# First version of a message-passing GNN layer in raw Bass: layernorm, node projection, edge gather, one-hot aggregation, node update

A Trainium2 kernel in raw Bass, reviewed for correctness before it was run.

## The reference

~~~python
import numpy as np
import jax
import jax.numpy as jnp
def _softmax(x, axis=-1):
    return jax.nn.softmax(x, axis=axis)
def _gelu(x):
    return jax.nn.gelu(x, approximate=True)
def _silu(x):
    return jax.nn.silu(x)
def _sigmoid(x):
    return jax.nn.sigmoid(x)
def _layernorm(x, axis=-1, eps=1e-05):
    m = jnp.mean(x, axis=axis, keepdims=True)
    v = jnp.var(x, axis=axis, keepdims=True)
    return (x - m) / jnp.sqrt(v + eps)
def _scatter_add(tgt, idx, src, axis=0):
    return tgt.at[idx].add(src)
def _segment_sum(src, seg, n):
    return jax.ops.segment_sum(src, seg, n)
kernel_name = 'mk_gnn_preln_d1_gnn_r32_bc9a25'
def setup_inputs(seed: int=0):
    np.random.seed(seed)
    _w = jnp.asarray
    def _rec_inputs():
        import jax
        import jax.numpy as jnp
        _gk = jax.random.key(seed)
        x = -0.0005121 + 1.001 * jax.random.normal(jax.random.fold_in(_gk, 1), (3125, 64), jnp.float32)
        _s = jax.random.randint(jax.random.fold_in(_gk, 2), (25000,), 0, 3125, jnp.int32)
        _d = jax.random.randint(jax.random.fold_in(_gk, 3), (25000,), 0, 3125, jnp.int32)
        _loop = jnp.arange(3125, dtype=jnp.int32)
        src = jnp.concatenate([_s, _d, _loop])
        dst = jnp.concatenate([_d, _s, _loop])
        _o = jnp.argsort(dst, stable=True)
        src = src[_o]
        dst = dst[_o]
        edge_attr_64 = 0.000189758 + 1.00013 * jax.random.normal(jax.random.fold_in(_gk, 12), (53125, 64), jnp.float32)
        return (x, src, dst, edge_attr_64)
    x, src, dst, edge_attr_64 = _rec_inputs()
    def _L0_gnn_setup():
        import jax, jax.numpy as jnp
        import numpy as np
        N_NODES = 50000
        N_EDGES = 25000
        IN_NODE = 64
        IN_EDGE = 64
        HIDDEN = 128
        OUT_NODE = 64
        def _linear_params(key, fan_in, fan_out):
            k1, k2 = jax.random.split(key)
            bound = 1.0 / np.sqrt(fan_in)
            W = jax.random.uniform(k1, (fan_out, fan_in), jnp.float32, -bound, bound)
            b = jax.random.uniform(k2, (fan_out,), jnp.float32, -bound, bound)
            return (W, b)
        key = jax.random.key(seed)
        ks = jax.random.split(key, 10)
        src_node_features = jax.random.normal(ks[0], (N_NODES, IN_NODE), jnp.float32)
        edge_index = jax.random.randint(ks[1], (2, N_EDGES), 0, N_NODES, dtype=jnp.int32).astype(jnp.int64)
        edge_attr = jax.random.normal(ks[2], (N_EDGES, IN_EDGE), jnp.float32)
        u = jax.random.normal(ks[3], (1, 16), jnp.float32)
        batch = jnp.zeros((N_NODES,), jnp.int64)
        W1a, b1a = _linear_params(ks[4], IN_NODE + IN_EDGE, HIDDEN)
        W1b, b1b = _linear_params(ks[5], HIDDEN, OUT_NODE)
        W2a, b2a = _linear_params(ks[6], IN_NODE + OUT_NODE, HIDDEN)
        W2b, b2b = _linear_params(ks[7], HIDDEN, OUT_NODE)
        Wr, br = _linear_params(ks[8], OUT_NODE + IN_NODE, OUT_NODE)
        return {'src_node_features': src_node_features, 'edge_index': edge_index, 'edge_attr': edge_attr, 'u': u, 'batch': batch, 'W1a': W1a, 'b1a': b1a, 'W1b': W1b, 'b1b': b1b, 'W2a': W2a, 'b2a': b2a, 'W2b': W2b, 'b2b': b2b, 'Wr': Wr, 'br': br}
    _L0_gnn_all = _L0_gnn_setup()
    _L0_gnn_in = {k: v for k, v in _L0_gnn_all.items() if k in ('u', 'W1a', 'b1a', 'W1b', 'b1b', 'W2a', 'b2a', 'W2b', 'b2b', 'Wr', 'br')}
    del _L0_gnn_all
    return {'x': x, 'src': src, 'dst': dst, 'edge_attr_64': edge_attr_64, 'L0_gnn_u': _L0_gnn_in['u'], 'L0_gnn_W1a': _L0_gnn_in['W1a'], 'L0_gnn_b1a': _L0_gnn_in['b1a'], 'L0_gnn_W1b': _L0_gnn_in['W1b'], 'L0_gnn_b1b': _L0_gnn_in['b1b'], 'L0_gnn_W2a': _L0_gnn_in['W2a'], 'L0_gnn_b2a': _L0_gnn_in['b2a'], 'L0_gnn_W2b': _L0_gnn_in['W2b'], 'L0_gnn_b2b': _L0_gnn_in['b2b'], 'L0_gnn_Wr': _L0_gnn_in['Wr'], 'L0_gnn_br': _L0_gnn_in['br']}
def reference(x, src, dst, edge_attr_64, L0_gnn_u, L0_gnn_W1a, L0_gnn_b1a, L0_gnn_W1b, L0_gnn_b1b, L0_gnn_W2a, L0_gnn_b2a, L0_gnn_W2b, L0_gnn_b2b, L0_gnn_Wr, L0_gnn_br):
    import jax
    import jax.numpy as jnp
    def _L0_gnn_ref(src_node_features, edge_index, edge_attr, u, batch, W1a, b1a, W1b, b1b, W2a, b2a, W2b, b2b, Wr, br):
        import jax, jax.numpy as jnp
        import numpy as np
        N_NODES = 50000
        N_EDGES = 25000
        IN_NODE = 64
        IN_EDGE = 64
        HIDDEN = 128
        OUT_NODE = 64
        def _linear_params(key, fan_in, fan_out):
            k1, k2 = jax.random.split(key)
            bound = 1.0 / np.sqrt(fan_in)
            W = jax.random.uniform(k1, (fan_out, fan_in), jnp.float32, -bound, bound)
            b = jax.random.uniform(k2, (fan_out,), jnp.float32, -bound, bound)
            return (W, b)
        n_nodes = src_node_features.shape[0]
        row, col = (edge_index[0], edge_index[1])
        msg = jnp.concatenate([src_node_features[col], edge_attr], axis=1)
        h = jax.nn.relu(msg @ W1a.T + b1a)
        h = h @ W1b.T + b1b
        sums = jax.ops.segment_sum(h, row, num_segments=n_nodes)
        counts = jax.ops.segment_sum(jnp.ones((h.shape[0],), h.dtype), row, num_segments=n_nodes)
        agg = sums / jnp.maximum(counts, 1.0)[:, None]
        z = jnp.concatenate([src_node_features, agg], axis=1)
        z = jax.nn.relu(z @ W2a.T + b2a)
        z = z @ W2b.T + b2b
        out = jnp.concatenate([z, src_node_features], axis=1) @ Wr.T + br
        return out
    edge_index = jnp.stack([src, dst])
    batch0 = jnp.zeros((3125,), jnp.int32)
    h = jnp.maximum(_layernorm(x, axis=-1), 0.0)
    x = x + _L0_gnn_ref(h, edge_index, edge_attr_64, L0_gnn_u, batch0, L0_gnn_W1a, L0_gnn_b1a, L0_gnn_W1b, L0_gnn_b1b, L0_gnn_W2a, L0_gnn_b2a, L0_gnn_W2b, L0_gnn_b2b, L0_gnn_Wr, L0_gnn_br)
    return x
_drawn_inputs = setup_inputs
def setup_inputs(seed=0):
    import zlib
    import numpy as np
    out = dict(_drawn_inputs(seed))
    spreads = {}
    factors = {'edge_attr_64': 8.0,
     'L0_gnn_W1a': 8.0,
     'L0_gnn_b1a': 31.231,
     'L0_gnn_W1b': 8.0,
     'L0_gnn_b1b': 60.644,
     'L0_gnn_b2a': 28.118,
     'L0_gnn_b2b': 11.325,
     'L0_gnn_br': 4.42}
    for name, (base, spread) in spreads.items():
        noise = np.random.default_rng([zlib.crc32(name.encode()), seed]).standard_normal(out[name].shape)
        drawn = base * np.exp(spread * noise) if base else spread * noise
        out[name] = jnp.asarray(drawn.astype(out[name].dtype))
    for name, factor in factors.items():
        out[name] = (out[name] * factor).astype(out[name].dtype)
    return out
~~~

## The kernel

A first version; none has passed the check yet.

The kernel normalises the nodes, projects them once through the node half of W1a, and stores that table in DRAM. It then walks 52 groups of 1024 edges, gathering projected rows by `dst`, adding the edge half and applying the two-layer message. Messages are summed per `src` in four PSUM banks by one-hot matmuls. A marked extra column carries the counts, and the mean, the second MLP and the residual follow with hand-placed semaphores.

~~~python
import concourse.bass as bass
from concourse import mybir
from contextlib import ExitStack
def gnn_layer(nc, x, src, dst, edge_attr, W1a, b1a, W1b, b1b, W2a, b2a, W2b, b2b, Wr, br, out):
    f32, i32 = mybir.dt.float32, mybir.dt.int32
    ALU, ACT, AX = mybir.AluOpType, mybir.ActivationFunctionType, mybir.AxisListType
    N, D = x.shape
    E = src.shape[0]
    HID = W1a.shape[0]
    NB = 25
    BN = N // NB
    K = 8
    GE = 128 * K
    NG = (E + GE - 1) // GE
    LAST = E - (NG - 1) * GE
    LP, LR = LAST // K, LAST % K
    MW = D + 1
    PER_BANK = 7
    NBANK = (NB + PER_BANK - 1) // PER_BANK
    EPS = 1e-5
    with ExitStack() as ctx:
        def sb(name, shape, dt=f32):
            return ctx.enter_context(nc.sbuf_tensor(name, shape, dt))
        def ps(name, shape, dt=f32):
            return ctx.enter_context(nc.psum_tensor(name, shape, dt))
        def sem(name):
            return ctx.enter_context(nc.semaphore(name))
        ident = sb("ident", [128, 128])
        ones_row = sb("ones_row", [1, 128])
        node_row = sb("node_row", [128, NB * BN])
        rec_mark = sb("rec_mark", [128, 1])
        w1a_in = sb("w1a_in", [HID, 2 * D])
        w1b_in = sb("w1b_in", [D, HID])
        w2a_in = sb("w2a_in", [HID, 2 * D])
        w2b_in = sb("w2b_in", [D, HID])
        wr_in = sb("wr_in", [D, 2 * D])
        w1aT = sb("w1aT", [2 * D, HID])
        weT = sb("weT", [D, HID])
        w1bT = sb("w1bT", [HID, D])
        w2aT = sb("w2aT", [2 * D, HID])
        w2bT = sb("w2bT", [HID, D])
        wrzT = sb("wrzT", [D, D])
        wrhT = sb("wrhT", [D, D])
        b1a_row = sb("b1a_row", [1, HID])
        b1b_row = sb("b1b_row", [1, D])
        br_row = sb("br_row", [1, D])
        b1b_all = sb("b1b_all", [128, D])
        br_all = sb("br_all", [128, D])
        b2a_col = sb("b2a_col", [HID, 1])
        b2b_col = sb("b2b_col", [D, 1])
        xs = sb("xs", [BN, NB, D])
        h_agg = sb("h_agg", [BN, NB, 2 * D])
        xc = sb("xc", [BN, NB, D])
        xsq = sb("xsq", [BN, NB, D])
        stat = sb("stat", [BN, 4, NB])
        hT = sb("hT", [D, NB, BN])
        proj = sb("proj", [BN, 2, HID])
        sums = sb("sums", [BN, NB, MW])
        cnt = sb("cnt", [BN, 3, NB])
        catT = sb("catT", [2 * D, 2, BN])
        z1T = sb("z1T", [HID, BN])
        zT = sb("zT", [D, BN])
        ot = sb("ot", [BN, NB, D])
        proj_dram = nc.dram_tensor("proj_dram", (N, HID), f32, kind="Internal").ap()
        idx_i = sb("idx_i", [NG, 2, GE], i32)
        idx_f = sb("idx_f", [NG, 2, GE])
        srcL = sb("srcL", [128, NG, K])
        dstL = sb("dstL", [128, NG, K], i32)
        srcq = sb("srcq", [128, NG, K])
        mark = sb("mark", [128, NG, K])
        ea = sb("ea", [128, 2, K, D])
        dst_now = sb("dst_now", [128, K], i32)
        pg = sb("pg", [128, K, HID])
        eaT = sb("eaT", [D, 128])
        rT = sb("rT", [HID, 128])
        msg = sb("msg", [128, MW])
        onehot = sb("onehot", [128, NB, BN])
        acc = ps("acc", [128, NBANK, 512])
        pA = ps("pA", [128, 512])
        pB = ps("pB", [128, 512])
        pC = ps("pC", [128, 512])
        pD = ps("pD", [128, 512])
        def acc_of(b):
            c = (b % PER_BANK) * MW
            return acc[0:BN, b // PER_BANK, c:c + MW]
        s_w = sem("weights_loaded")
        s_x = sem("x_loaded")
        s_idx = sem("indices_loaded")
        s_pad = sem("pads_set")
        s_id = sem("identity_made")
        s_iota = sem("node_row_made")
        s_v = sem("vector_step")
        s_a = sem("scalar_step")
        s_tr = sem("pe_transposed")
        s_ev = sem("vector_evacuated")
        s_proj = sem("projection_made")
        s_pe_ev = sem("projection_evacuated")
        s_pst = sem("projection_stored")
        s_ea = [sem("edges_loaded_0"), sem("edges_loaded_1")]
        s_stage = sem("indices_staged")
        s_g = [sem(f"rows_gathered_{k}") for k in range(K)]
        s_eT = sem("edges_transposed")
        s_eTe = sem("edges_T_evacuated")
        s_h = sem("hidden_made")
        s_r = sem("hidden_relu")
        s_m = sem("message_made")
        s_me = sem("message_evacuated")
        s_used = sem("tile_accumulated")
        s_sum = sem("sums_evacuated")
        s_cat = sem("mean_made")
        s_ct = sem("cat_transposed")
        s_cte = sem("cat_evacuated")
        s_z1 = sem("z1_made")
        s_z1e = sem("z1_relu")
        s_z = sem("z_made")
        s_ze = sem("z_biased")
        s_o = sem("out_made")
        s_oe = sem("out_added")
        s_out = sem("out_stored")
        NW = 12
        block = ctx.enter_context(nc.Block())
        @block.sync
        def _(sp):
            sp.wait_ge(s_pad, 1)
            for n, a in enumerate((src, dst)):
                sp.dma_start(idx_i[0:NG - 1, n, :], a[0:(NG - 1) * GE].rearrange("(g e) -> g e", e=GE)).then_inc(s_idx, 16)
                sp.dma_start(idx_i[NG - 1:NG, n, 0:LAST], a[(NG - 1) * GE:E].rearrange("(g e) -> g e", g=1)).then_inc(s_idx, 16)
            sp.dma_start(xs[:], x.rearrange("(b p) f -> p b f", p=BN)).then_inc(s_x, 16)
            for t, a in ((w1a_in, W1a), (w1b_in, W1b), (w2a_in, W2a), (w2b_in, W2b), (wr_in, Wr)):
                sp.dma_start(t[:], a).then_inc(s_w, 16)
            for t, a in ((b1a_row, b1a), (b1b_row, b1b), (br_row, br)):
                sp.dma_start(t[:], a.rearrange("(o n) -> o n", o=1)).then_inc(s_w, 16)
            for t, a in ((b1b_all, b1b), (br_all, br)):
                sp.dma_start(t[:], a.rearrange("(o n) -> o n", o=1).to_broadcast((128, D))).then_inc(s_w, 16)
            for t, a in ((b2a_col, b2a), (b2b_col, b2b)):
                sp.dma_start(t[:], a.rearrange("(n o) -> n o", o=1)).then_inc(s_w, 16)
            for b in range(NB):
                sp.wait_ge(s_pe_ev, b + 1)
                sp.dma_start(proj_dram[b * BN:(b + 1) * BN, :], proj[:, b % 2, :]).then_inc(s_pst, 16)
            for g in range(2):
                sp.dma_start(ea[:, g, :, :], edge_attr[g * GE:(g + 1) * GE, :].rearrange("(p k) f -> p k f", k=K)).then_inc(s_ea[g], 16)
            def load(g, slot):
                sp.wait_ge(s_used, g * K - K)
                sp.dma_start(ea[:, slot, :, :], edge_attr[bass.ds(g * GE, GE), :].rearrange("(p k) f -> p k f", k=K)).then_inc(s_ea[slot], 16)
            with sp.Fori(1, NG // 2 - 1) as i:
                load(i * 2, 0)
                load(i * 2 + 1, 1)
            load(NG - 2, 0)
            sp.wait_ge(s_used, (NG - 2) * K)
            g0 = (NG - 1) * GE
            sp.dma_start(ea[0:LP, 1, :, :], edge_attr[g0:g0 + LP * K, :].rearrange("(p k) f -> p k f", k=K)).then_inc(s_ea[1], 16)
            sp.dma_start(ea[LP:LP + 1, 1, 0:LR, :], edge_attr[g0 + LP * K:E, :].rearrange("(p k) f -> p k f", k=LR)).then_inc(s_ea[1], 16)
            sp.wait_ge(s_oe, NB)
            sp.dma_start(out.rearrange("(b p) f -> p b f", p=BN), ot[:]).then_inc(s_out, 16)
            sp.wait_ge(s_out, 16)
        @block.gpsimd
        def _(pool):
            nc.gpsimd.memset(idx_i[:, 0, :], NB * BN)
            nc.gpsimd.memset(idx_i[:, 1, :], N - 1).then_inc(s_pad, 1)
            nc.gpsimd.memset(ident[:], 0.0).then_inc(s_id, 1)
            pool.wait_ge(s_id, 1)
            nc.gpsimd.affine_select(out=ident[:], in_=ident[:], compare_op=ALU.not_equal, fill=1.0, base=0,
                                    pattern=[[-1, 128]], channel_multiplier=1).then_inc(s_id, 1)
            nc.gpsimd.iota(node_row[:], pattern=[[1, NB * BN]], base=0, channel_multiplier=0,
                           allow_small_or_imprecise_dtypes=True).then_inc(s_iota, 1)
            nc.gpsimd.iota(rec_mark[:], pattern=[[0, 1]], base=1, channel_multiplier=1,
                           allow_small_or_imprecise_dtypes=True).then_inc(s_iota, 1)
            nc.gpsimd.memset(ones_row[:], 1.0).then_inc(s_iota, 1)
            pool.wait_ge(s_pst, 16 * NB)
            with pool.Fori(0, NG) as g:
                pool.wait_ge(s_stage, g + 1)
                for k in range(K):
                    pool.indirect_dma_start(out=pg[:, k, :], out_offset=None, in_=proj_dram,
                                            in_offset=bass.IndirectOffsetOnAxis(ap=dst_now[:, k:k + 1], axis=0)
                                            ).then_inc(s_g[k], 16)
        @block.vector
        def _(dve):
            done = [0]
            def link(ins):
                done[0] += 1
                ins.then_inc(s_v, 1)
                dve.wait_ge(s_v, done[0])
            V = nc.vector
            dve.wait_ge(s_x, 16)
            bc = (BN, NB, D)
            link(V.tensor_reduce(stat[:, 0, :], xs[:], axis=AX.X, op=ALU.add))
            link(V.tensor_scalar(stat[:, 0, :], stat[:, 0, :], 1.0 / D, None, ALU.mult))
            link(V.tensor_tensor(xc[:], xs[:], stat[:, 0, :].unsqueeze(2).to_broadcast(bc), ALU.subtract))
            link(V.tensor_tensor(xsq[:], xc[:], xc[:], ALU.mult))
            link(V.tensor_reduce(stat[:, 1, :], xsq[:], axis=AX.X, op=ALU.add))
            link(V.tensor_scalar(stat[:, 1, :], stat[:, 1, :], 1.0 / D, EPS, ALU.mult, ALU.add))
            dve.wait_ge(s_a, 1)
            link(V.reciprocal(stat[:, 3, :], stat[:, 2, :]))
            link(V.tensor_tensor(xc[:], xc[:], stat[:, 3, :].unsqueeze(2).to_broadcast(bc), ALU.mult))
            link(V.tensor_scalar(h_agg[:, :, 0:D], xc[:], 0.0, None, ALU.max))
            dve.wait_ge(s_idx, 64)
            link(V.tensor_copy(idx_f[:], idx_i[:]))
            for n, (dst_t, src_p) in enumerate(((w1aT, pA[0:2 * D, 0:HID]), (weT, pB[0:D, 0:HID]), (w1bT, pC[0:HID, 0:D]),
                                                (w2aT, pD[0:2 * D, 0:HID]), (w2bT, pA[0:HID, 0:D]), (wrzT, pB[0:D, 0:D]),
                                                (wrhT, pC[0:D, 0:D]))):
                dve.wait_ge(s_tr, n + 1)
                V.tensor_copy(dst_t[:], src_p).then_inc(s_ev, 1)
            n = 7
            for k in range(K):
                for m, dst_t in enumerate((srcL, dstL)):
                    dve.wait_ge(s_tr, n + 1)
                    V.tensor_copy(dst_t[:, :, k], (pA, pB)[m][:, 0:NG]).then_inc(s_ev, 1)
                    n += 1
            for b in range(NB):
                dve.wait_ge(s_tr, n + 1)
                V.tensor_copy(hT[:, b, :], (pC, pD)[b % 2][0:D, 0:BN]).then_inc(s_ev, 1)
                n += 1
            dve.wait_ge(s_ev, n)
            MAGIC = 1.5 * 2 ** 23
            link(V.tensor_scalar(srcq[:], srcL[:], 1.0 / BN, 0.5 / BN - 0.5, ALU.mult, ALU.add))
            link(V.tensor_scalar(srcq[:], srcq[:], MAGIC, -MAGIC, ALU.add, ALU.add))
            link(V.scalar_tensor_tensor(mark[:], srcq[:], -float(BN), srcL[:], ALU.mult, ALU.add))
            link(V.tensor_scalar(mark[:], mark[:], 1.0, None, ALU.add))
            dve.wait_ge(s_iota, 2)
            link(V.reciprocal(rec_mark[:], rec_mark[:]))
            for b in range(NB):
                dve.wait_ge(s_proj, b + 1)
                if b >= 2:
                    dve.wait_ge(s_pst, 16 * (b - 1))
                V.tensor_copy(proj[:, b % 2, :], (pA, pB)[b % 2][0:BN, 0:HID]).then_inc(s_pe_ev, 1)
            with dve.Fori(0, NG) as g:
                with dve.If(g > 0):
                    for k in range(K):
                        dve.wait_ge(s_g[k], g * 16)
                V.tensor_copy(dst_now[:], dstL[:, bass.ds(g, 1), :].rearrange("p a k -> p (a k)")).then_inc(s_stage, 1)
                for k in range(K):
                    dve.wait_ge(s_eT, g * K + k + 1)
                    V.tensor_copy(eaT[:], pA[0:D, 0:128]).then_inc(s_eTe, 1)
                    if k == 0:
                        with dve.If(g > 0):
                            dve.wait_ge(s_used, g * K)
                    else:
                        dve.wait_ge(s_used, g * K + k)
                    V.tensor_scalar(onehot[:].rearrange("p b n -> p (b n)"), node_row[:],
                                    srcL[:, bass.ds(g, 1), k], None, ALU.is_equal)
                    V.tensor_copy(msg[:, D:MW], mark[:, bass.ds(g, 1), k])
                    dve.wait_ge(s_m, g * K + k + 1)
                    V.tensor_tensor(msg[:, 0:D], pC[:, 0:D], b1b_all[:], ALU.add).then_inc(s_me, 1)
            dve.wait_ge(s_used, NG * K)
            for b in range(NB):
                ins = V.tensor_copy(sums[:, b, :], acc_of(b))
            link(ins)
            link(V.tensor_scalar(cnt[:, 0, :], sums[:, :, D], rec_mark[0:BN, :], 1.0, ALU.mult, ALU.max))
            link(V.reciprocal(cnt[:, 1, :], cnt[:, 0, :]))
            V.tensor_tensor(h_agg[:, :, D:2 * D], sums[:, :, 0:D], cnt[:, 1, :].unsqueeze(2).to_broadcast(bc),
                            ALU.mult).then_inc(s_cat, 1)
            for b in range(NB):
                dve.wait_ge(s_ct, b + 1)
                V.tensor_copy(catT[:, b % 2, :], (pA, pB)[b % 2][0:2 * D, 0:BN]).then_inc(s_cte, 1)
                dve.wait_ge(s_z, b + 1)
                V.tensor_scalar(zT[:], pD[0:D, 0:BN], b2b_col[:], None, ALU.add).then_inc(s_ze, 1)
                dve.wait_ge(s_o, b + 1)
                link(V.tensor_tensor(ot[:, b, :], pC[0:BN, 0:D], xs[:, b, :], ALU.add))
                V.tensor_tensor(ot[:, b, :], ot[:, b, :], br_all[0:BN, :], ALU.add).then_inc(s_oe, 1)
        @block.scalar
        def _(act):
            A = nc.scalar
            act.wait_ge(s_v, 6)
            A.activation(stat[:, 2, :], stat[:, 1, :], ACT.Sqrt).then_inc(s_a, 1)
            with act.Fori(0, NG) as g:
                for k in range(K):
                    act.wait_ge(s_h, g * K + k + 1)
                    A.activation(rT[:], pB[:, 0:128], ACT.Relu).then_inc(s_r, 1)
            for b in range(NB):
                act.wait_ge(s_z1, b + 1)
                A.activation(z1T[:], pA[0:HID, 256:256 + BN], ACT.Relu, bias=b2a_col[:]).then_inc(s_z1e, 1)
        @block.tensor
        def _(pe):
            T = nc.tensor
            pe.wait_ge(s_w, 16 * NW)
            pe.wait_ge(s_id, 2)
            jobs = [(pA[0:2 * D, 0:HID], w1a_in[:]), (pB[0:D, 0:HID], w1a_in[:, D:2 * D]), (pC[0:HID, 0:D], w1b_in[:]),
                    (pD[0:2 * D, 0:HID], w2a_in[:]), (pA[0:HID, 0:D], w2b_in[:]), (pB[0:D, 0:D], wr_in[:, 0:D]),
                    (pC[0:D, 0:D], wr_in[:, D:2 * D])]
            for n, (o, a) in enumerate(jobs):
                if n >= 4:
                    pe.wait_ge(s_ev, n - 3)
                T.transpose(o, a, ident[0:a.shape[0], 0:a.shape[0]]).then_inc(s_tr, 1)
            n = 7
            pe.wait_ge(s_v, 10)
            pe.wait_ge(s_ev, 7)
            for k in range(K):
                for m in range(2):
                    if k:
                        pe.wait_ge(s_ev, n - 1)
                    T.transpose((pA, pB)[m][:, 0:NG], idx_f[:, m, :].rearrange("g (p k) -> g k p", k=K)[:, k, :],
                                ident[0:NG, 0:NG]).then_inc(s_tr, 1)
                    n += 1
            for b in range(NB):
                if b >= 2:
                    pe.wait_ge(s_ev, n - 1)
                T.transpose((pC, pD)[b % 2][0:D, 0:BN], h_agg[:, b, 0:D], ident[0:BN, 0:BN]).then_inc(s_tr, 1)
                n += 1
            pe.wait_ge(s_ev, n)
            pe.wait_ge(s_iota, 3)
            for b in range(NB):
                if b >= 2:
                    pe.wait_ge(s_pe_ev, b - 1)
                o = (pA, pB)[b % 2][0:BN, 0:HID]
                T.matmul(o, hT[:, b, :], w1aT[0:D, :], start=True, stop=False)
                T.matmul(o, ones_row[:, 0:BN], b1a_row[:], start=False, stop=True).then_inc(s_proj, 1)
            pe.wait_ge(s_pe_ev, NB)
            def group(g, slot, first):
                pe.wait_ge(s_ea[slot], ea_count(g, slot))
                for k in range(K):
                    t = g * K + k
                    T.transpose(pA[0:D, 0:128], ea[:, slot, k, :], ident[:]).then_inc(s_eT, 1)
                    pe.wait_ge(s_g[k], g * 16 + 16)
                    T.matmul(pB[:, 0:128], pg[:, k, :], ident[:], start=True, stop=False)
                    pe.wait_ge(s_eTe, t + 1)
                    T.matmul(pB[:, 0:128], weT[:], eaT[:], start=False, stop=True).then_inc(s_h, 1)
                    pe.wait_ge(s_r, t + 1)
                    T.matmul(pC[:, 0:D], rT[:], w1bT[:], start=True, stop=True).then_inc(s_m, 1)
                    pe.wait_ge(s_me, t + 1)
                    for b in range(NB):
                        last = T.matmul(acc_of(b), onehot[:, b, :], msg[:], start=(first and k == 0 and b % PER_BANK == 0),
                                        stop=False, skip_group_check=True)
                    last.then_inc(s_used, 1)
            def ea_count(g, slot):
                return g * 8 + (16 if slot == 0 else 8)
            group(0, 0, True)
            group(1, 1, False)
            with pe.Fori(1, NG // 2 - 1) as i:
                group(i * 2, 0, False)
                group(i * 2 + 1, 1, False)
            group(NG - 2, 0, False)
            pe.wait_ge(s_ea[1], (NG // 2 + 1) * 16)
            group(NG - 1, 1, False)
            pe.wait_ge(s_cat, 1)
            for b in range(NB):
                if b >= 2:
                    pe.wait_ge(s_oe, b - 1)
                T.transpose((pA, pB)[b % 2][0:2 * D, 0:BN], h_agg[:, b, :], ident[0:BN, 0:BN]).then_inc(s_ct, 1)
                pe.wait_ge(s_cte, b + 1)
                T.matmul(pA[0:HID, 256:256 + BN], w2aT[:], catT[:, b % 2, :], start=True, stop=True).then_inc(s_z1, 1)
                pe.wait_ge(s_z1e, b + 1)
                T.matmul(pD[0:D, 0:BN], w2bT[:], z1T[:], start=True, stop=True).then_inc(s_z, 1)
                pe.wait_ge(s_ze, b + 1)
                T.matmul(pC[0:BN, 0:D], zT[:], wrzT[:], start=True, stop=False)
                T.matmul(pC[0:BN, 0:D], hT[:, b, :], wrhT[:], start=False, stop=True).then_inc(s_o, 1)
_INS = ['x', 'src', 'dst', 'edge_attr_64'] + ['L0_gnn_' + w for w in ('W1a', 'b1a', 'W1b', 'b1b', 'W2a', 'b2a', 'W2b', 'b2b', 'Wr', 'br')]
def kernel(**inputs):
    import numpy as np
    import concourse.bacc as bacc
    from concourse.bass_utils import run_bass_kernel_spmd
    nc = bacc.Bacc("TRN2", target_bir_lowering=False, num_devices=1)
    arrays, args = {}, []
    for name in _INS:
        a = np.ascontiguousarray(inputs[name])
        arrays[f"in_{name}"] = a
        args.append(nc.dram_tensor(f"in_{name}", a.shape, mybir.dt.from_np(a.dtype), kind="ExternalInput").ap())
    args.append(nc.dram_tensor("out_0", inputs['x'].shape, mybir.dt.float32, kind="ExternalOutput").ap())
    gnn_layer(nc, *args)
    r = run_bass_kernel_spmd(nc, [arrays], core_ids=[0])
    return r.results[0]["out_0"]
~~~

## The check

The check is the build for the chip, then a run in the instruction-level simulator with its race detector on. The run must end, and the outputs must be finite and agree with the reference within bounds. The ways it can end:

A. it passes
B. a data race: two accesses to the same memory (SBUF, PSUM or DRAM) that nothing orders, a PSUM bank conflict among them
C. a semaphore race: a wait that different increments can meet, or an increment or clear that is not ordered with a wait and can change what the wait sees
D. deadlock or hang: instructions wait on each other for ever, whether the build finds the cycle, the simulator stops, or the run times out
E. NaN or inf turns up in an output or on the way
F. wrong values: finite, but they differ from the reference by more than the check allows
G. a read of memory that was never written or still holds another tile's data, or an access out of bounds
H. the build refuses the kernel: no space, an operand or instruction that the hardware rules do not allow, or a check of the builder such as low-precision accumulation
I. the chip stops the program with an error

## The review, before the run

**Sizes.** N=3125, NB=25, BN=125, E=53125, NG=52, LAST=901, LP=112, LR=5. `acc` takes four banks and pA to pD one each, eight in all. A bank of `acc` holds 7·65=455 columns. SBUF use is roughly 130 KiB per partition.

**Projection stores (`proj`, `s_pst`).** DVE fills `proj[:, b % 2, :]`. SP stores it after `sp.wait_ge(s_pe_ev, b + 1)`. DVE refills a half after `dve.wait_ge(s_pst, 16 * (b - 1))`.
- Nothing makes SP wait for store 0 before it issues store 1, so both are in flight when DVE reaches b=2 and waits for 16.
- The two stores add to the same `s_pst`, so increments of store 1 can help meet a wait meant for store 0.
- The Trainium skill's "DMA: Bandwidth & Descriptors" says completion is not FIFO per issuing engine. It also says an HWDGE copy on k engines posts 16−k at once.
- With 125 partitions k is 5, so each store posts 11 immediately. Two issued stores give 22, and the wait for 16 can pass before store 0 has been read out.
- The same holds at every later b, with stores b−2 and b−1. The pool's wait for `16 * NB` is a full total and is sound.
- This place deserves the least trust.

**Other DMA semaphores.**
- `s_w` (12·16) and `s_idx` (64) are waited only at their totals. DVE and ACT inherit the weights through PE's `s_tr` and `s_h`.
- `s_ea` has one semaphore per slot. A reload waits for `g * K - K` tiles, meaning group g−2 is finished, so only one load per slot is pending. Slot 1 ends with 27 DMAs, and PE waits for 27·16=432 before the weaker 416.
- `s_g[k]` has one semaphore per column. DVE waits for `g * 16` on all eight before restaging `dst_now`. It has by then also passed `s_m` for tile (g−1, 7), so PE has read all of `pg`.

**Edge loop, tile t.**
- pA: PE waits `s_eTe` t+1 before the next transpose.
- pB: PE waits `s_r`. pC: PE waits `s_me`.
- `onehot` and `msg`: DVE waits `s_used` ≥ t, and skips this only for t=0.
- `eaT` and `rT`: rewritten after a PE increment that follows their last read.
- Loops: SP and PE cover groups 2 to 49 in `Fori(1, 25)`, then 50 and 51. DVE, ACT and Pool run 52 trips. The counts close at 416, with no cycle found.

**PSUM accumulation.** `start` is set only on the first tile for b=0, 7, 14 and 21, the first matmul in each bank. The other slices find clear bits and overwrite, and later tiles add. This matches the skill's "PSUM — Partial Sum Buffer".

**Setup transposes.** `s_tr` and `s_ev` reach 7+16+25=48. Each bank is rewritten only after its own evacuation. PE's `s_v` wait of 10 covers both `h_agg` and `idx_f`.

**Tail.** pA holds the transpose and z1 in separate columns, and PE waits for `s_cte` and then `s_z1e`, so two engines never meet in that bank. pC is rewritten after `s_ze`, which DVE raises after the previous read of pC. `catT`, `z1T` and `zT` are covered.

**Indices and padding.** Edge g·1024+8p+k lands at the same (p, k) in both the indices and `ea`. Padded `src` is 3125, which matches no node, and padded `dst` is 3124, which is in range. Stale `ea` rows in the last group come from group 49 and are finite.

**Numerics.** The rounded quotient stays within about 0.496 of its integer, so the magic constant gives the floor. The mark is p+1, and multiplying its sum by 1/(p+1) returns the count to within rounding. Weight halves, biases and the residual follow the reference.

**Same-engine order.** Unmarked DVE writes precede the marked one that PE waits for, and in-order completion covers them. Dependent DVE steps use `link`.

Chances: A 24%, B 10%, C 55%, D 2%, E 1%, F 3%, G 1%, H 3%, I 1%.

Forecast: C

## The result

The version failed with a semaphore race.

~~~text
SemaphoreRace: DVE (I-351) waits for semaphore $112 projection_stored >= 16, which can be met by SP (I-71) (incremented it to 16) and also by SP (I-73) (incremented it to 32): on hardware the wait may pass after either.
~~~

## The repair

A later version passed the same check. Against the failing version:

~~~diff
--- before.py
+++ after.py
@@ -95,7 +95,7 @@
         s_ev = sem("vector_evacuated")
         s_proj = sem("projection_made")
         s_pe_ev = sem("projection_evacuated")
-        s_pst = sem("projection_stored")
+        s_pst = [sem("projection_stored_0"), sem("projection_stored_1")]
         s_ea = [sem("edges_loaded_0"), sem("edges_loaded_1")]
         s_stage = sem("indices_staged")
         s_g = [sem(f"rows_gathered_{k}") for k in range(K)]
@@ -117,6 +117,7 @@
         s_o = sem("out_made")
         s_oe = sem("out_added")
         s_out = sem("out_stored")
+        s_gate = sem("passed")
         NW = 12
         block = ctx.enter_context(nc.Block())
         @block.sync
@@ -136,7 +137,7 @@
                 sp.dma_start(t[:], a.rearrange("(n o) -> n o", o=1)).then_inc(s_w, 16)
             for b in range(NB):
                 sp.wait_ge(s_pe_ev, b + 1)
-                sp.dma_start(proj_dram[b * BN:(b + 1) * BN, :], proj[:, b % 2, :]).then_inc(s_pst, 16)
+                sp.dma_start(proj_dram[b * BN:(b + 1) * BN, :], proj[:, b % 2, :]).then_inc(s_pst[b % 2], 16)
             for g in range(2):
                 sp.dma_start(ea[:, g, :, :], edge_attr[g * GE:(g + 1) * GE, :].rearrange("(p k) f -> p k f", k=K)).then_inc(s_ea[g], 16)
             def load(g, slot):
@@ -166,9 +167,11 @@
             nc.gpsimd.iota(rec_mark[:], pattern=[[0, 1]], base=1, channel_multiplier=1,
                            allow_small_or_imprecise_dtypes=True).then_inc(s_iota, 1)
             nc.gpsimd.memset(ones_row[:], 1.0).then_inc(s_iota, 1)
-            pool.wait_ge(s_pst, 16 * NB)
+            pool.wait_ge(s_pst[0], 16 * ((NB + 1) // 2))
+            pool.wait_ge(s_pst[1], 16 * (NB // 2))
             with pool.Fori(0, NG) as g:
                 pool.wait_ge(s_stage, g + 1)
+                pool.sem_inc(s_gate, 1)
                 for k in range(K):
                     pool.indirect_dma_start(out=pg[:, k, :], out_offset=None, in_=proj_dram,
                                             in_offset=bass.IndirectOffsetOnAxis(ap=dst_now[:, k:k + 1], axis=0)
@@ -221,26 +224,26 @@
             for b in range(NB):
                 dve.wait_ge(s_proj, b + 1)
                 if b >= 2:
-                    dve.wait_ge(s_pst, 16 * (b - 1))
+                    dve.wait_ge(s_pst[b % 2], 16 * (b // 2))
                 V.tensor_copy(proj[:, b % 2, :], (pA, pB)[b % 2][0:BN, 0:HID]).then_inc(s_pe_ev, 1)
-            with dve.Fori(0, NG) as g:
-                with dve.If(g > 0):
+            def group(g, first):
+                if not first:
                     for k in range(K):
                         dve.wait_ge(s_g[k], g * 16)
                 V.tensor_copy(dst_now[:], dstL[:, bass.ds(g, 1), :].rearrange("p a k -> p (a k)")).then_inc(s_stage, 1)
                 for k in range(K):
                     dve.wait_ge(s_eT, g * K + k + 1)
                     V.tensor_copy(eaT[:], pA[0:D, 0:128]).then_inc(s_eTe, 1)
-                    if k == 0:
-                        with dve.If(g > 0):
-                            dve.wait_ge(s_used, g * K)
-                    else:
+                    if k or not first:
                         dve.wait_ge(s_used, g * K + k)
                     V.tensor_scalar(onehot[:].rearrange("p b n -> p (b n)"), node_row[:],
                                     srcL[:, bass.ds(g, 1), k], None, ALU.is_equal)
                     V.tensor_copy(msg[:, D:MW], mark[:, bass.ds(g, 1), k])
                     dve.wait_ge(s_m, g * K + k + 1)
                     V.tensor_tensor(msg[:, 0:D], pC[:, 0:D], b1b_all[:], ALU.add).then_inc(s_me, 1)
+            group(0, True)
+            with dve.Fori(1, NG) as g:
+                group(g, False)
             dve.wait_ge(s_used, NG * K)
             for b in range(NB):
                 ins = V.tensor_copy(sums[:, b, :], acc_of(b))
@@ -307,6 +310,7 @@
             pe.wait_ge(s_pe_ev, NB)
             def group(g, slot, first):
                 pe.wait_ge(s_ea[slot], ea_count(g, slot))
+                pe.sem_inc(s_gate, 1)
                 for k in range(K):
                     t = g * K + k
                     T.transpose(pA[0:D, 0:128], ea[:, slot, k, :], ident[:]).then_inc(s_eT, 1)
~~~

## Which parts matter

Each of these was run through the same check:

- only the part of the repair at lines 120 to 120 (from `NW = 12`) of the failing version: failed with a semaphore race, as before
- the repair without its part at lines 234 to 237 (from `if k == 0:`) of the failing version: passed the check
- the repair without its part at lines 244 to 310 (from `dve.wait_ge(s_used, NG * K)`) of the failing version: deadlocked ("DeadlockException: Deadlock detected! / simulate(): machine quiescent with 53 timeline(s) still parked — deadlock: /   core 0 I-187: parked on SemWait { wait: SyncWait { sync_type: semaphore, id: 116, ant_name: Some("indices_staged"), wait_mode: sem_ge_reg, wait_value: None, wait_reg: Some("Pool_tmp_184") }, receive_overhead_ns: 8 }")

## Why

**The fault.** All 25 projection stores add to one semaphore: `sp.dma_start(proj_dram[b * BN:(b + 1) * BN, :], proj[:, b % 2, :]).then_inc(s_pst, 16)`. DVE refills a half of `proj` after `dve.wait_ge(s_pst, 16 * (b - 1))`. That wait asks for a partial total of a semaphore that a later store can also raise.

**How the message comes about.**
- The message names a wait for `>= 16`. `16 * (b - 1)` is 16 only at b=2, and Pool's wait on the same semaphore asks for 400. The waiter is therefore DVE's third projection trip.
- SP issues store 0 after `s_pe_ev` reaches 1, and store 1 after it reaches 2. DVE raised both counts on trips 0 and 1, and SP has no wait on `s_pst` between the two stores.
- Store 2 needs `s_pe_ev` at 3, which DVE raises only after the wait in question. The two SP instructions in the message can only be stores 0 and 1.
- One store brings the semaphore to 16 and the other to 32. Nothing orders store 1's increments after DVE's wait, so the wait does not say which store supplied its 16. DVE wants store 0, because it is about to overwrite `proj[:, 0, :]`.

**What removes it.** The repair makes `s_pst` a list of two, has SP increment `s_pst[b % 2]`, and has DVE wait with `dve.wait_ge(s_pst[b % 2], 16 * (b // 2))`. At b=2 the wait is 16 on semaphore 0, and only store 0 has been issued on it. At b=4 it is 32, from stores 0 and 2. Store b cannot be issued before the wait of trip b, so each wait asks for everything issued so far on its semaphore. This is a cure, because store b−2 must have finished before its half is refilled.

Pool's two waits follow from the split. Thirteen even stores give `16 * ((NB + 1) // 2)` = 208, and twelve odd stores give `16 * (NB // 2)` = 192.

**What the runs of parts say.**
- Declaring `s_gate` alone fails as before. A semaphore that nothing uses changes nothing.
- Leaving out the change at `if k == 0:` still passes, so that rewrite is not needed.
- Leaving out lines 244 to 310 deadlocks, but this comes from half a restructuring. The DVE edge loop has become `def group(g, first)`, and the missing lines hold its only calls. The only increment of `s_stage` is in that body, so it is never emitted.
- In that run Pool stands at `pool.wait_ge(s_stage, g + 1)` in its first trip. DVE has gone straight from the projection loop to `dve.wait_ge(s_used, NG * K)`. PE, in group 0, needs the gathers that Pool never issues. The run says nothing against the original loop.

**What is not settled.** No run applies the `s_pst` split alone. By the code it is enough to repair the printed message: the list, SP's increment, DVE's wait and Pool's two waits (not run).

No wait names `s_gate`, so its increments hold nothing back. Whether they, or the peeled first DVE group, avoid a later report that the first one hid is not shown. The one run with the `s_pst` split but without PE's `sem_inc` also lacked the DVE calls.

## On a chip

It could do harm on a chip. By the Trainium skill's "DMA: Bandwidth & Descriptors", a DMA issued from SP posts 16−k increments at once. With 125 partitions on the SBUF side k is at most 5, so two issued stores give at least 22 before any data is confirmed, and DVE may overwrite `proj[:, 0, :]` while store 0 still reads it, leaving wrong rows in `proj_dram` with no error. This rests on that page and the code; no chip run is shown.

## The review in hindsight

The review named the semaphore, DVE's wait, the two stores and the letter. The deciding step was to ask which stores can be outstanding when DVE waits: "Nothing makes SP wait for store 0 before it issues store 1, so both are in flight when DVE reaches b=2 and waits for 16." The tool reported a wait for 16 that either of two SP increments can meet.

It separated this wait correctly from Pool's wait for `16 * NB`, which asks for the full total. It also carried the problem to a consequence by working out k for 125 partitions.

Its other passages, on the edge loop, `s_g` and `s_ea`, are not contradicted by any run shown. The runs also do not prove them for the original text, since the passing versions shown carry the peeled DVE loop and the `s_gate` increments as well.

## What to carry to other kernels

For every DMA semaphore, count how many transfers may have been issued on it before a wait passes. If the wait asks for less than their total, a later transfer can help meet it, unless its issue is ordered after the completion of the earlier ones or the waiting engine has already waited for the total. In a double buffer whose halves may both be in flight, check that each half has its own completion semaphore and that each refill waits for everything issued so far on that half. When reading a repair by parts, check whether a part that fails when left out is needed itself or only completes another edit, such as the calls of a newly defined function.
